# A change to a kernel

A Trainium2 kernel in Tile. Each change is traced through the code before it is run; then its result is given, and at the end why.

## The inputs

The reference program's inputs, by name, type and shape:

~~~text
x: float32 [32, 100, 256]
ctx_1024: float32 [32, 361, 256]
L0_attn_Wq_down: float32 [256, 1024]
L0_attn_Wk_down: float32 [256, 1024]
L0_attn_Wv_down: float32 [256, 1024]
L0_attn_Wq_up_c: float32 [64, 8]
L0_attn_Wq_up_e: float32 [64, 8]
L0_attn_Wk_up_c: float32 [64, 8]
L0_attn_Wk_up_e: float32 [64, 8]
L0_attn_Wv_up: float32 [64, 16]
L0_attn_Wc: float32 [256, 256]
L0_xattn_Wq: float32 [256, 256]
L0_xattn_bq: float32 [256]
L0_xattn_Wk: float32 [256, 256]
L0_xattn_bk: float32 [256]
L0_xattn_Wv: float32 [256, 256]
L0_xattn_bv: float32 [256]
L0_xattn_Wo: float32 [256, 256]
L0_xattn_bo: float32 [256]
L0_ffn_gate_w: float32 [64, 256]
L0_ffn_gate_b: float32 [64]
L0_ffn_w1: float32 [64, 176, 256]
L0_ffn_w2: float32 [64, 256, 176]
L0_ffn_w3: float32 [64, 176, 256]
L0_ffn_ws1: float32 [352, 256]
L0_ffn_ws2: float32 [256, 352]
L0_ffn_ws3: float32 [352, 256]
L1_attn_Wq: float32 [256, 256]
L1_attn_bq: float32 [256]
L1_attn_Wk: float32 [256, 256]
L1_attn_bk: float32 [256]
L1_attn_Wv: float32 [256, 256]
L1_attn_bv: float32 [256]
L1_attn_Wo: float32 [256, 256]
L1_attn_bo: float32 [256]
L1_xattn_Wqkv: float32 [768, 256]
L1_xattn_Wout: float32 [256, 256]
L1_xattn_b_out: float32 [256]
L1_xattn_Wgate: float32 [256, 256]
L1_xattn_b_gate: float32 [256]
L1_xattn_gamma: float32 [256]
L1_xattn_beta: float32 [256]
L1_ffn_norm1_w: float32 [256]
L1_ffn_w1: float32 [1024, 256]
L1_ffn_act_scale: float32 [1]
L1_ffn_act_bias: float32 [1]
L1_ffn_norm2_w: float32 [1024]
L1_ffn_w2: float32 [256, 1024]
~~~

## The kernel

This version passes the check below. Parts that the changes do not touch are left out, as marked.

~~~python
import math
from contextlib import ExitStack
import numpy as np
import concourse.bass as bass
import concourse.tile as tile
from concourse import mybir
from concourse._compat import with_exitstack
from concourse.masks import make_identity
F32 = mybir.dt.float32
BF16 = mybir.dt.bfloat16
I32 = mybir.dt.int32
U32 = mybir.dt.uint32
AF = mybir.ActivationFunctionType
ALU = mybir.AluOpType
AX = mybir.AxisListType
PSUM = bass.MemoryType.PSUM
DRAM = bass.MemoryType.DRAM
B, T, D = 32, 100, 256
S = 361
GB = 2
NG = B // GB
GT = GB * T
NTOK = B * T
KC = D // 128
H16 = 16
R46 = 46
E, TOPK, CAP = 64, 6, 128
# ... lines 28 to 32 left out
CH = 121
CHW = (121, 121, 119)
NEG = -1.0e30
# ... lines 36 to 78 left out
    def tile(self, tag, make, size=1, long=False):
        r = Ref(self.tags[tag], make)
        r.size, r.long = size, long
        r.order = r.tag.made
        r.tag.made += 1
        return r
    def op(self, eng, cost, fn, r=(), w=(), pri=0, lat=0.0, alloc=(), slack=0.0):
        o = Op()
        o.eng, o.cost, o.lat, o.fn, o.pri, o.i = eng, cost, lat, fn, pri, len(self.ops)
        o.deps, o.outs, o.end = {}, [], None
        o.slack = slack
        o.alloc = [ref for ref in alloc if ref.first is None]
        o.uses = {}
        for refs, writes in ((r, False), (w, True)):
            for x in refs:
                ref, key = x if isinstance(x, tuple) else (x, None)
                for k, p, wr in ref.touch:
                    if (wr or writes) and (k is None or key is None or k == key) and p is not o:
                        o.deps[p] = True
                if ref.make is not None and ref.first is None and ref not in o.alloc:
                    o.alloc.append(ref)
                if ref.first not in (None, o):
                    o.deps.setdefault(ref.first, False)
                if ref not in o.uses:
                    o.uses[ref] = True
                    ref.left += 1
                if writes and key is None:
                    ref.touch = [(None, o, True)]
                else:
                    ref.touch.append((key, o, writes))
        for ref in alloc:
            if ref.first not in (None, o):
                o.deps.setdefault(ref.first, False)
        for ref in o.alloc:
            if ref not in o.uses:
                o.uses[ref] = True
                ref.left += 1
            ref.first = o
        for p in o.deps:
            p.outs.append(o)
        self.ops.append(o)
        return o
# ... lines 121 to 215 left out
def tile_decoder(ctx: ExitStack, tc: tile.TileContext, d, out):
    nc = tc.nc
    const = ctx.enter_context(tc.tile_pool(name="const", bufs=1))
    dram = ctx.enter_context(tc.tile_pool(name="dram", bufs=1, space=DRAM))
    wd = ctx.enter_context(tc.tile_pool(name="wd", bufs=2, space=DRAM))
# ... lines 221 to 232 left out
    def table(pool, name, eng=None):
        return load(pool, name, list(d[name].shape), d[name], eng)
    ident = const.tile([128, 128], F32, name="ident")
    make_identity(nc, ident)
# ... lines 237 to 242 left out
    tables = [dram.tile([E * NTOK, 2], F32, tag=f"tab{k}", name=f"tab{k}") for k in range(TOPK)]
    x_dram = dram.tile([NTOK + CAP, D], F32, name="x_dram")
    y_dram = [dram.tile([NTOK + CAP, D], F32, tag=f"y{i}", name=f"y{i}") for i in range(2)]
    heads = lambda t: t.rearrange("p (h c) -> p h c", c=16)
    wide = lambda t, n: t.unsqueeze(2).broadcast_to([t.shape[0], t.shape[1], n])
    kT2 = lambda t: t.rearrange("p (k t) -> p k t", k=KC)
    def mm(cols, n, width=1, bf16=False):
        if bf16:
            return n * max(0.42e-3 * cols / n + 3e-3, 0.07) + 0.03
        one = max(1.68e-3 * cols / n + 8e-3, 0.2)
        if width > 1:
            one = {2: 0.11, 3: 0.068, 4: max(0.42e-3 * cols / n, 0.054)}[width]
        return n * one + 0.03
    class Kit:
        def __init__(self, sb, ps, step, **margins):
            self.fl, self.sb, self.pri, self.made = Flow(step, **margins), sb, 0, {}
            self.fl.banks("ps", 8)
            self.banks = ps.tile([128, 8, 512], F32, name="banks")
            def warm(t, n):
                t = t if len(t.shape) == 2 else t[:, 0, :]
                for _ in range(n):
                    nc.tensor.matmul(t[:, 0:256], lhsT=onesw[:, 0:128], rhs=onesw, start=True, stop=True,
                                     skip_group_check=True)
            self.fl.warm = warm
        def op(self, eng, cost, fn, r=(), w=(), pri=None, **k):
            return self.fl.op(eng, cost, fn, r, w, pri=self.pri if pri is None else pri, **k)
        def V(self, tag, shape, bufs=2, dtype=F32):
            if tag not in self.fl.tags:
                self.fl.tag(tag, bufs)
            n = self.fl.tags[tag].bufs
            return self.fl.tile(
                tag, lambda: self.sb.tile(shape, dtype, tag=tag, name=tag, bufs=n))
# ... lines 275 to 285 left out
        def P1(self, long=False):
            return self.fl.tile("ps", lambda b: self.banks[:, b, :], long=long)
        def P4(self):
            return self.fl.tile("ps", lambda b: self.banks[:, b : b + 4, :], 4)
        def P2(self):
            return [self.fl.tile("ps", lambda b: self.banks[:, b : b + 2, :], 2) for _ in "01"]
        def pow_of(self, r, n):
            self.op("POOL", 0.4 + 0.16 * n, lambda: nc.gpsimd.tensor_tensor(
                r[:, 0:n], r[:, 0:n], mhalf[0 : r.t.shape[0], 0:n], ALU.pow), w=[r])
        def norm(self, tag, srcs, dsts, eps, more=()):
            n, m = len(srcs), len(more)
            mv, r = self.V(f"mv{tag}", [T, n, 8]), self.V(f"rs{tag}", [T, n + m])
            nr = self.V(f"nr{tag}", [T, n + m])
            def stats():
# ... lines 300 to 310 stand in the diff
                    nc.gpsimd.tensor_scalar(nr.t, r.t, mv[:, 0, 0:1], -1.0, ALU.mult, ALU.mult)
                else:
                    nc.gpsimd.tensor_tensor(nr.t, r.t, mv[:, :, 0], ALU.mult)
                    nc.gpsimd.tensor_scalar(nr.t, nr.t, -1.0, None, ALU.mult)
            self.op("POOL", 0.3 * min(n, 2), shift, r=[r, mv], w=[nr])
            for i, (o, ref) in reversed(list(enumerate(list(dsts) + list(more)))):
                x, xr = srcs[min(i, n - 1)]
# ... lines 318 to 320 left out
    def transposes(dst, src, n=KC):
        for k in range(n):
            nc.tensor.transpose(
                dst[:, k * T : (k + 1) * T], src[:, k * 128 : (k + 1) * 128], ident[0:T, 0:T])
    def dense(dst, lhs, w):
        lhs = lhs.t if isinstance(lhs, Ref) else lhs
        n = lhs.shape[1]
        for k in range(n):
            nc.tensor.matmul(dst, lhsT=lhs[:, k, :], rhs=w[:, k, :], start=(k == 0), stop=(k == n - 1))
    def attend(po, vs, Ps, first, last):
        for r in range(4):
            for j in range(4):
                nc.tensor.matmul(
                    po[32 * j : 32 * j + 32, r * T : (r + 1) * T],
                    lhsT=vs[:, 4 * r + j, :], rhs=Ps[j // 2][0 : vs.shape[0], j % 2, r, :],
                    start=(first and r == 0), stop=last, skip_group_check=True)
    def compact(k, pos, odd, sgd, b=None):
        oo = lambda: odd.t if b is None else odd[:, :, b, :]
        so = lambda: sgd.t if b is None else sgd[b]
        for j in range(4):
            k.op("SP", 0.5, lambda j=j: nc.sync.dma_start(
                oo().rearrange("(r j) c n -> j c r n", j=4)[j], pos[32 * j : 32 * j + 16, :, :]),
                r=[pos], w=[(odd, (b, j))], lat=2.2)
        k.op("SP", 0.5, lambda: nc.sync.dma_start(
            so().rearrange("(r j) n -> j r n", j=4),
            pos.t.rearrange("(j q) r n -> j q r n", q=32)[:, 16, :, :]),
            r=[pos], w=[(sgd, b)], lat=2.2)
    def maxrows(k, nmx, qpad, key, cols):
        p, nmT = k.P1(), k.V("nmT", [H16, T], 3)
        k.op("PE", 0.25, lambda: nc.tensor.transpose(p[0:H16, 0:T], nmx.t, ident[0:T, 0:T]),
             r=[nmx], w=[p], alloc=[nmT])
        k.op("ACT", 0.25, lambda: nc.scalar.activation(nmT.t, p[0:H16, 0:T], AF.Copy),
             r=[p], w=[nmT])
        for r in range(4):
            k.op("SP", 0.5, lambda r=r: nc.sync.dma_start(
                qpad.t.rearrange("(j q) r n -> j q r n", q=32)[:, 16, r, cols],
                nmT[4 * r : 4 * r + 4, :]), r=[nmT], w=[(qpad, (key, r))], lat=2.2)
    ps0 = ExitStack()
    psa = ps0.enter_context(tc.tile_pool(name="psa", bufs=4, space=PSUM))
    def bank(name):
        return psa.tile([128, 512], F32, tag="a", name=name)
    phase0 = ExitStack()
    cA = phase0.enter_context(tc.tile_pool(name="cA", bufs=1))
    cB = ctx.enter_context(tc.tile_pool(name="cB", bufs=1, side="right"))
    wqk0 = cA.tile([128, KC, 4, 128], F32, name="wqk0")
    wv0 = cA.tile([128, KC, D], F32, name="wv0")
    with tc.tile_pool(name="prep0", bufs=2) as prep:
        for i, (nm, up, n) in enumerate((("wqd", "upq", 32), ("wkd", "upk", 32), ("wvd", "upv", 32))):
            wdn = prep.tile([128, 8, D], F32, tag="wd", name=nm)
# ... lines 370 to 398 stand in the diff
        later[stage].append(lambda: nc.sync.dma_start(t, src))
        return t
    def d2(stage, pool, name):
        n = d[name].shape[1]
        return defer(stage, pool, name, [128, KC, n], d[name].rearrange("(k p) n -> p k n", p=128))
    def dcol(stage, pool, name):
        return defer(stage, pool, name, [128, KC], d[name].rearrange("(k p) -> p k", p=128))
    def drow(stage, pool, name, parts, n=D):
        src = d[name].rearrange("(o n) -> o n", o=1).broadcast_to([parts, n])
# ... lines 408 to 410 left out
    spread2, wc0 = dtable("a", cA, "spread2"), d2("a", cA, "wc")
    wqx, wkx, wvx, wox = (d2("x", cA, n) for n in ("wqx", "wkx", "wvx", "wox"))
    bqx, bkx, bvx = (dcol("x", cA, n) for n in ("bqx", "bkx", "bvx"))
    box = drow("x", cA, "box", T)
    pairmask = dtable("x", cA, "pairmask")
    gwT, gb = d2("r", cA, "gwT"), drow("r", cA, "gate_b", T, E)
    ws13 = d2("s", cA, "ws13")
    ws2 = cA.tile([128, 3, D], F32, name="ws2")
# ... lines 419 to 422 left out
    bvl_ = cA.tile([128, KC, T], F32, name="bvl_")
    strict_ = cA.tile([T, T], F32, name="strict_")
    nc.gpsimd.memset(strict_, 1.0)
    nc.gpsimd.affine_select(
        out=strict_, in_=strict_, compare_op=ALU.is_gt, fill=0.0, base=0,
        pattern=[[1, T]], channel_multiplier=-1)
    strict, onesb = (cA.tile([T, T], BF16, name=n) for n in ("strict", "onesb"))
    nc.vector.tensor_copy(strict, strict_)
    nc.vector.memset(onesb, 1.0)
    ex_i = cA.tile([T, E], I32, name="ex_i")
    nc.gpsimd.iota(ex_i, pattern=[[1, E]], base=0, channel_multiplier=0)
    ex = cA.tile([T, E], F32, name="ex")
    nc.vector.tensor_copy(ex, ex_i)
    tok_i = cA.tile([T, B], I32, name="tok_i")
    nc.gpsimd.iota(tok_i, pattern=[[T, B]], base=-NTOK, channel_multiplier=1)
    tok = cA.tile([T, B], F32, name="tok")
    nc.vector.tensor_copy(tok, tok_i)
    slot_i = cA.tile([CAP, 1], I32, name="slot_i")
    nc.gpsimd.iota(slot_i, pattern=[[0, 1]], base=0, channel_multiplier=1)
    slotno = cA.tile([CAP, 1], F32, name="slotno")
    nc.vector.tensor_copy(slotno, slot_i)
    zero = cA.tile([128, 2 * CAP], F32, name="zero")
    nc.vector.memset(zero, 0.0)
    for k in range(TOPK):
        nc.scalar.dma_start(
            tables[k].rearrange("(e t) o -> e t o", e=E)[:, 0:CAP, :],
            zero[0:E].rearrange("e (t o) -> e t o", o=2))
    nc.scalar.dma_start(x_dram[NTOK : NTOK + CAP, :], zero)
    nc.scalar.dma_start(y_dram[0][NTOK : NTOK + CAP, :], zero)
    taken = cA.tile([T, E], BF16, name="taken")
# ... lines 453 to 475 left out
        for o, nm in enumerate(("bout", "bgate"))]
# ... lines 477 to 480 left out
    def constants(k):
# ... lines 482 to 485 left out
        k.op("DVE", 0.5, lambda: nc.vector.tensor_scalar(ws2, ws2, 0.5, None, ALU.mult),
             w=[refs["s"]])
# ... lines 488 to 495 left out
        k.op("DVE", 0.43, lambda: nc.vector.tensor_tensor(box, p[0:T, 0:D], box, ALU.add),
             r=[p], w=[refs["x"]])
        k.op("SP", 0.5, lambda: nc.sync.dma_start(
            y_dram[1].rearrange("(a p) n -> p a n", p=128),
            zero.unsqueeze(1).broadcast_to([128, (NTOK + CAP) // 128, D])), w=[yd[1]], lat=12.0,
            pri=3)
        return refs
    PIECES = [(i, j) for i in range(2) for j in range(2)]
    def prepare(k, step):
# ... lines 505 to 507 left out
        if step < 8:
            i, j = PIECES[step % 4]
            nm, dst, nk = names[i]
# ... lines 511 to 517 left out
                k.op("DVE", 1.2, lambda: nc.vector.tensor_reduce(
                    s[:, j : j + 1], wf.t, AX.X, ALU.add, apply_absolute_value=True),
                    r=[wf], w=[(s, j)])
                if j == 1:
                    p = k.P1()
                    k.op("PE", 0.3, lambda: nc.tensor.matmul(
                        p[:, 0:2], lhsT=ones, rhs=s[:, 0:2], start=True, stop=True),
                        r=[s], w=[p])
# ... lines 526 to 535 left out
                k.op("DVE", 0.8, lambda: nc.vector.tensor_scalar(
                    wf.t, wf.t, s[:, 3:4], MAGIC, ALU.mult, ALU.add), r=[s], w=[wf])
                k.op("DVE", 0.8, lambda: nc.vector.tensor_scalar(
                    wf.t, wf.t, MAGIC + 1.0, MAGIC - 1.0, ALU.min, ALU.max), w=[wf])
                k.op("DVE", 0.8, lambda: nc.vector.tensor_scalar(
                    out, wf.t, MAGIC, None, ALU.subtract), r=[wf])
# ... lines 542 to 544 left out
        for t, nm in ((wraw, "wout"), (wg, "wgateT")):
# ... lines 546 to 554 left out
        for m in range(KC):
            p = k.P1()
            k.op("PE", mm(512, 2), lambda m=m, p=p: dense(
                p[:, 0:D], wraw[:, :, m * 128 : (m + 1) * 128], wg.t), r=[wraw, wg], w=[p])
            k.op("DVE", 0.42, lambda m=m, p=p: nc.vector.tensor_copy(
                wog[:, m, D : 2 * D], p[:, 0:D]), r=[p])
        p = k.P1()
        k.op("PE", mm(512, 2), lambda p=p: dense(p[0:T, 0:D], bl.t, wg.t), r=[bl, wg], w=[p])
        k.op("DVE", 0.42, lambda p=p: nc.vector.tensor_tensor(
            bog[:, D : 2 * D], bog[:, D : 2 * D], p[0:T, 0:D], ALU.add),
            r=[p, k.refs["1"]])
    def pair(k, u):
        op, V, P1, P4, C = k.op, k.V, k.P1, k.P4, k.refs
        bs = range(GB)
        bT = lambda b: slice(b * T, (b + 1) * T)
        Xs = [V("x", [T, D], 8) for b in bs]
        xr = [(lambda x=x: x.t, x) for x in Xs]
        xT, cR = V("xT", [128, KC, GT], 3), V("cR", [128, KC, 4, GB, 2, R46])
        op("SP", 0.5, lambda: nc.sync.dma_start(
            xT.t, d["xT"][u].rearrange("(k p) t -> p k t", p=128)), w=[xT], lat=3.0, slack=SLACK)
        for b in bs:
# ... lines 576 to 581 left out
        pmain, prot, ttmp = P1(), P1(), [V("tmp", [128, GT]) for _ in "eo"]
        for p, c0, dst in ((prot, 2, [er] + ttmp), (pmain, 0, [sp])):
# ... lines 584 to 586 left out
            op("PE", mm(4 * GT, 4), project, r=[xT], w=[p], alloc=dst)
        op("ACT", 0.5, lambda p=pmain: nc.scalar.activation(
            sp.t.rearrange("p c n -> p (c n)"), p[:, 0 : 2 * GT], AF.Copy), r=[pmain], w=[sp])
        overb = lambda t: t.unsqueeze(1).broadcast_to([128, GB, T])
        byb = lambda t: t.rearrange("p (b t) -> p b t", b=GB)
        part = lambda i, p=prot: byb(p[:, i * GT : (i + 1) * GT])
        for i in range(2):
            op("DVE", 0.37, lambda i=i: nc.vector.tensor_tensor(
                byb(er[:, i, :]), part(i), overb(rot0[2 * i]), ALU.mult), r=[prot], w=[(er, i)])
            op("DVE", 0.37, lambda i=i: nc.vector.tensor_tensor(
                byb(ttmp[i].t), part(1 - i), overb(rot0[2 * i + 1]), ALU.mult), r=[prot], w=[ttmp[i]])
            op("POOL", 0.6, lambda i=i: nc.gpsimd.tensor_tensor(
# ... lines 599 to 605 left out
                dd.t[w, 8:16].rearrange("(o i) h n -> (i h) o n", o=2),
                er[64 * w : 64 * w + 64, :, :]), r=[er], w=[(dd, 1 + w)], lat=2.2)
        qpad, kpad = k.ring("qpad", pads0[0]), k.ring("kpad", pads0[1])
        for w, pad in enumerate((qpad, kpad)):
            for j in range(4):
                op("SP", 0.5, lambda w=w, j=j, pad=pad: nc.sync.dma_start(
                    pad[32 * j : 32 * j + 16, :, :],
# ... lines 613 to 618 stand in the diff
            op("PE", mm(2 * D, 2), lambda b=b, p=p: dense(p[0:T, 0:D], xT[:, :, bT(b)], wv0),
# ... lines 620 to 651 stand in the diff
            op("ACT", 0.5, lambda po=po, pos=pos: nc.scalar.activation(
                pos.t, po[:, 0 : 4 * T].rearrange("p (r t) -> p r t", r=4), AF.Copy),
                r=[po], w=[pos])
            compact(k, pos, odd, sgd, b)
        od, sg = V("od", [128, KC, GT]), V("sg", [GB * H16, T])
        op("SP", 0.5, lambda: nc.sync.dma_start(
            sg.t, sgd.t.rearrange("b h n -> (b h) n")), r=[sgd], w=[sg], lat=2.2)
        op("SP", 0.5, lambda: nc.sync.dma_start(
            od.t, odd.t.rearrange("(m h) c b n -> (h c) m (b n)", m=KC)), r=[odd], w=[od], lat=2.2)
        op("DVE", 0.8, lambda: nc.vector.reciprocal(sg.t, sg.t), w=[sg])
        p, yT = P1(), V("yT", [128, KC, GT])
        def spreads(p=p):
            for m in range(KC):
                for b in bs:
# ... lines 666 to 668 left out
        op("PE", mm(4 * T, 4), spreads, r=[sg, C["a"]], w=[p], alloc=[yT])
        op("DVE", 0.58, lambda p=p: nc.vector.tensor_tensor(
            yT.t, od.t, kT2(p[:, 0 : KC * GT]), ALU.mult), r=[p, od], w=[yT])
        def residual(lhs, w, cost, dsts, srcs, c):
            for b in bs:
                p = P1()
                op("PE", cost, lambda b=b, p=p: dense(p[0:T, 0:D], lhs[:, :, bT(b)], w),
                   r=[lhs, c], w=[p])
                op("DVE", 0.43, lambda b=b, p=p: nc.vector.tensor_tensor(
                    dsts[b].t, srcs[b].t, p[0:T, 0:D], ALU.add), r=[p, srcs[b]], w=[dsts[b]])
        def turned(tag):
            p, t = P1(), V(tag, [128, KC, GT])
            def turn():
                for b in bs:
                    for kk in range(KC):
                        c = (kk * GB + b) * T
                        nc.tensor.transpose(
                            p[:, c : c + T], Xs[b][:, kk * 128 : (kk + 1) * 128], ident[0:T, 0:T])
            op("PE", 0.7, turn, r=Xs, w=[p], alloc=[t])
            op("ACT", 0.5, lambda: nc.scalar.activation(
                t.t, kT2(p[:, 0 : KC * GT]), AF.Copy), r=[p], w=[t])
            return t
        residual(yT, wc0, mm(2 * D, 2), Xs, Xs, C["a"])
        k.norm("a", xr, xr, 1e-5)
        x1 = turned("x1")
        for b in bs:
            op("POOL", 0.73, lambda b=b: nc.gpsimd.tensor_tensor(
                Xs[b].t, Xs[b].t, box, ALU.add), r=[C["x"]], w=[Xs[b]])
        QT, KT = V("QT", [128, 2, GT]), V("KT", [128, 2, GB * R46])
# ... lines 698 to 701 left out
        op("PE", mm(4 * GT, 4), queries, r=[x1, C["x"]], w=[p], alloc=[QT])
        def biased(p=p):
            for c in range(2):
                nc.scalar.activation(QT[:, c, :], p[:, c * GT : (c + 1) * GT], AF.Identity,
                                     bias=bqx[:, c : c + 1], scale=SC32)
        op("ACT", 0.66, biased, r=[p, C["x"]], w=[QT])
        p = P1()
        n = GB * R46
        def keys(p=p):
            for c in range(2):
                for kk in range(KC):
                    for j in range(4):
                        h = 4 * c + j
                        nc.tensor.matmul(
                            p[32 * j : 32 * j + 32, c * n : (c + 1) * n].rearrange(
                                "p (b i) -> p b i", b=GB),
                            lhsT=wkx[:, kk, 32 * h : 32 * h + 32], rhs=cR[:, kk, j, :, c, :],
                            start=(c == 0 and kk == 0), stop=(kk == KC - 1), skip_group_check=True)
        op("PE", mm(16 * n, 16, 3), keys, r=[cR, C["x"]], w=[p], alloc=[KT])
        def kbias(p=p):
            for c in range(2):
                nc.scalar.activation(KT[:, c, :], p[:, c * n : (c + 1) * n], AF.Identity,
                                     bias=bkx[:, c : c + 1])
        op("ACT", 0.5, kbias, r=[p, C["x"]], w=[KT])
        ps = P4()
        sv = lambda: ps[0:T, :, 0 : GB * 2 * R46].rearrange("p j (h i) -> p j h i", i=R46)
        full = [T, 4, 2 * GB, R46]
        def xscores():
            for b in bs:
                for c in range(2):
                    for j in range(4):
                        n = R46 if 4 * c + j == 0 else R46 - 1
                        o = (b * 2 + c) * R46
                        nc.tensor.matmul(
                            ps[0:T, j, o : o + n], lhsT=QT[32 * j : 32 * j + 32, c, bT(b)],
                            rhs=KT[32 * j : 32 * j + 32, c, b * R46 : b * R46 + n],
                            start=True, stop=True)
        P, nm = V("Px", full), V("nm", [T, 4, 2 * GB])
        op("DVE", 0.25, lambda: nc.vector.memset(sv()[:, :, :, 45:46], NEG), r=[QT, KT], w=[ps],
           alloc=[P, nm])
        op("PE", mm(16 * R46, 16, 2), xscores, r=[QT, KT], w=[ps])
# ... lines 743 to 756 stand in the diff
            def turn(p=p, h=h):
                for jj in range(2):
                    for b in bs:
                        c = (jj * GB + b) * T
                        nc.tensor.transpose(
                            p[0:92, c : c + T],
                            P[:, 2 * h + jj, 2 * b : 2 * b + 2, :].rearrange("p c i -> p (c i)"),
                            ident[0:T, 0:T])
            op("PE", 0.7, turn, r=[P], w=[p], alloc=[pT])
            op("ACT", 0.5, lambda p=p, h=h: nc.scalar.activation(
                pT[:, 2 * h : 2 * h + 2, :, :].rearrange("p j b t -> p (j b t)"),
                p[0:92, 0 : 4 * T], AF.Copy), r=[p], w=[(pT, h)])
        p = P1()
        def values(p=p):
            for j in range(4):
                for b in bs:
# ... lines 773 to 780 left out
        op("DVE", 0.69, lambda p=p: nc.vector.tensor_tensor(
            Vx.t.rearrange("p j b c -> p (j b) c"), p[0:92, :].rearrange("p (i c) -> p i c", c=64),
            pairmask.unsqueeze(1).broadcast_to([92, 4 * GB, 64]), ALU.mult), r=[p, C["x"]], w=[Vx])
        p, OT = P1(), V("OT", [128, 2, GT])
        def xattend(p=p):
            for h in range(2):
                for b in bs:
# ... lines 788 to 792 left out
        op("PE", mm(8 * T, 8, 2), xattend, r=[Vx, pT], w=[p], alloc=[OT])
        op("ACT", 0.5, lambda p=p: nc.scalar.activation(
            OT.t, kT2(p[:, 0 : 2 * GT]), AF.Copy), r=[p], w=[OT])
        residual(OT, wox, mm(2 * D, 2), Xs, Xs, C["x"])
        k.norm("b", xr, xr, 1e-5)
        x2 = turned("x2")
        for b in bs:
# ... lines 800 to 802 left out
        p = P1()
        def logits(p=p):
            for b in bs:
                dense(p[0:T, b * E : (b + 1) * E], x2[:, :, bT(b)], gwT)
        op("PE", 0.8, logits, r=[x2, C["r"]], w=[p])
        lg = lambda p=p: p[0:T, 0 : GB * E].rearrange("p (b e) -> p b e", e=E)
        bce = lambda t: t.unsqueeze(2).broadcast_to([T, GB, E])
# ... lines 810 to 846 stand in the diff
                nc.tensor.matmul(o, lhsT=strict, rhs=sel[:, b, :], start=True, stop=False)
                nc.tensor.matmul(o, lhsT=onesb, rhs=taken, start=False, stop=True)
# ... lines 849 to 872 stand in the diff
                    out=tables[kk],
# ... lines 874 to 879 stand in the diff
            def up(i=i, cw=cw, p=p):
                for w in range(2):
                    o = w * SI + i * 128
                    dense(p[0:cw, w * GT : (w + 1) * GT], ws13[:, :, o : o + cw], x2.t)
            op("PE", mm(4 * GT, 4), up, r=[x2, C["s"]], w=[p], alloc=[th, hT])
            op("ACT", 0.33, lambda p=p, th=th, cw=cw: nc.scalar.activation(
                th[0:cw], p[0:cw, 0:GT], AF.Tanh, scale=0.5), r=[p], w=[th])
            op("DVE", 0.36, lambda p=p, th=th, cw=cw: nc.vector.scalar_tensor_tensor(
                th[0:cw], th[0:cw], 1.0, p[0:cw, 0:GT], ALU.add, ALU.mult), r=[p], w=[th])
            op("DVE", 0.36, lambda i=i, p=p, th=th, cw=cw: nc.vector.tensor_tensor(
                hT[0:cw, i, :], th[0:cw], p[0:cw, GT : 2 * GT], ALU.mult),
                r=[p, th], w=[(hT, i)])
        zs = [V("z", [T, D]) for b in bs]
        for b in bs:
            p = P1()
            def down(b=b, p=p):
                for i, cw in enumerate(SW):
                    nc.tensor.matmul(p[0:T, 0:D], lhsT=hT[0:cw, i, bT(b)], rhs=ws2[0:cw, i, :],
                                     start=(i == 0), stop=(i == 2))
            op("PE", mm(3 * D, 3), down, r=[hT, C["s"]], w=[p], alloc=[zs[b]])
            op("DVE", 0.43, lambda b=b, p=p: nc.vector.tensor_tensor(
                zs[b].t, Xs[b].t, p[0:T, 0:D], ALU.add), r=[p, Xs[b]], w=[zs[b]])
        for b in bs:
# ... lines 903 to 905 left out
    def slots(k):
        half = TOPK // 2
        parts = [k.V(n, [E, half, CAP, 2], 1) for n in ("oh", "prod")]
        slot, sv = k.V("s", [E, CAP, 2]), k.V("e", [CAP, 2, E])
        sidx, sw = k.V("sidx", [CAP, E], 1, I32), k.V("sw", [CAP, E], 1)
        for kk in range(TOPK):
            k.op("SP", 0.5, lambda kk=kk: nc.sync.dma_start(
                parts[kk // half][:, kk % half, :, :],
                tables[kk].rearrange("(e t) o -> e t o", e=E)[:, 0:CAP, :]),
                r=[(tb, kk)], w=[(parts[kk // half], kk)], lat=2.5)
        k.op("DVE", 0.65, lambda: nc.vector.tensor_tensor(
            parts[0].t, parts[0].t, parts[1].t, ALU.add), r=[parts[1]], w=[parts[0]])
        k.op("DVE", 0.9, lambda: nc.vector.tensor_reduce(
            slot.t, parts[0].t.rearrange("p k c o -> p c o k"), AX.X, ALU.add),
            r=[parts[0]], w=[slot])
        p = k.P1()
        def turn():
            for o in range(2):
                nc.tensor.transpose(p[0:CAP, o * E : (o + 1) * E], slot[:, :, o], ident[0:E, 0:E])
        k.op("PE", 0.4, turn, r=[slot], w=[p])
        def indices():
            nc.vector.tensor_scalar(sw.t, p[0:CAP, E : 2 * E], 0.5, None, ALU.mult)
            nc.vector.tensor_scalar(
                sv[:, 0, :], p[0:CAP, 0:E], 0.0, slotno, ALU.is_equal, ALU.mult)
            nc.vector.tensor_scalar(sv[:, 1, :], p[0:CAP, 0:E], float(NTOK), None, ALU.add)
            nc.vector.tensor_tensor(sidx.t, sv[:, 0, :], sv[:, 1, :], ALU.add)
        k.op("DVE", 0.9, indices, r=[p], w=[sidx, sw, sv])
        return sidx, sw
    def expert(k, e, sidx, sw):
        op, V, P1 = k.op, k.V, k.P1
        other = e % 2
        w13, w2e = V("P", [128, KC, 2 * IM], 4), V(("pT", "hT")[other], [IC, 2, D])
# ... lines 938 to 942 left out
        op("POOL", 1.0, lambda: nc.gpsimd.indirect_dma_start(
# ... lines 944 to 966 left out
        op("DVE", 0.43, lambda p=p: nc.vector.scalar_tensor_tensor(
            he.t, he.t, 1.0, p[0:IC, 0 : 2 * CAP].rearrange("p (i c) -> p i c", i=2),
            ALU.add, ALU.mult), r=[p], w=[he])
        op("DVE", 0.43, lambda p=p: nc.vector.tensor_tensor(
            he.t, he.t, p[0:IC, 2 * CAP : 4 * CAP].rearrange("p (i c) -> p i c", i=2), ALU.mult),
            r=[p], w=[he])
# ... lines 973 to 985 left out
    with phase0:
# ... lines 987 to 990 left out
        with tc.tile_pool(name="wa", bufs=2) as wa, tc.tile_pool(
            name="psl0", bufs=1, space=PSUM) as ps, tc.manual_schedule():
# ... lines 993 to 1005 left out
    def sequence(kit, i):
        op, V, W, ring, P1, P4 = kit.op, kit.V, kit.W, kit.ring, kit.P1, kit.P4
# ... lines 1008 to 1022 left out
        op("POOL", 0.25, lambda: nc.gpsimd.tensor_scalar(
            cr.t, cst[:, :, 1], 1e-5, None, ALU.add), r=[cst], w=[cr])
# ... lines 1025 to 1059 left out
            op("DVE", 0.53, lambda o=o, p=p: nc.vector.tensor_tensor(
                kc[:, o, :], p[:, 0:S], cosk1, ALU.mult), r=[p], w=[(kc, o)])
            op("DVE", 0.53, lambda o=o, p=p: nc.vector.tensor_tensor(
                ks[:, o, :], p[:, 0:S], sink1, ALU.mult), r=[p], w=[(ks, o)])
        op("POOL", 0.96, lambda: nc.gpsimd.tensor_tensor(
            kc[:, 0, :], kc[:, 0, :], ks[:, 1, :], ALU.subtract), r=[(ks, 1)], w=[(kc, 0)])
        op("POOL", 0.96, lambda: nc.gpsimd.tensor_tensor(
            kc[:, 1, :], kc[:, 1, :], ks[:, 0, :], ALU.add), r=[(ks, 0)], w=[(kc, 1)])
        kpad = ring("kpad", kpads)
# ... lines 1069 to 1099 left out
        op("POOL", 0.73, lambda: nc.gpsimd.tensor_tensor(XR.t, XR.t, xb.t, ALU.add),
           r=[xb], w=[XR])
# ... lines 1102 to 1112 left out
        op("DVE", 0.69, lambda p=p: nc.vector.tensor_tensor(qk[0:T, :], p[0:T, :], bqkl, ALU.add),
           r=[p], w=[qk])
# ... lines 1115 to 1120 left out
        op("DVE", 0.42, lambda p=p: nc.vector.tensor_tensor(vv.t, p[0:T, 0:D], bvl, ALU.add),
           r=[p], w=[vv])
        op("POOL", 0.73, lambda: nc.gpsimd.tensor_tensor(XR.t, XR.t, bol, ALU.add), w=[XR])
# ... lines 1124 to 1132 left out
            op("DVE", 0.69, lambda: nc.vector.scalar_tensor_tensor(
                pd.t, qk[0:T, :], 1e-6, p[0:T, :], ALU.add, ALU.mult), r=[p, qk], w=[pd])
            op("DVE", 0.69, lambda: nc.vector.tensor_reduce(
                dst(p), heads(pd.t), AX.X, ALU.add), r=[pd], w=[out or p])
# ... lines 1137 to 1140 left out
        op("POOL", 1.06, lambda: nc.gpsimd.tensor_tensor(
            heads(qf[0:T, :]), heads(qk[0:T, :]), wide(si.t, 16), ALU.mult), r=[qk, si], w=[qf])
# ... lines 1143 to 1146 left out
        op("DVE", 0.2, lambda p=p: nc.vector.tensor_scalar(
            p[0:T, 16:32], p[0:T, 16:32], -1.0, 1.0, ALU.max, ALU.min), w=[(p, 1)])
# ... lines 1149 to 1151 left out
        op("PE", 0.3, lambda p=p: nc.tensor.matmul(
            p[0:T, 0:H16], lhsT=ones[0:T, 0:T], rhs=cc.t, start=True, stop=True), r=[cc], w=[p])
# ... lines 1154 to 1218 left out
        qpad = ring("qpad", qpads)
# ... lines 1220 to 1223 left out
        nmx = V("nmx", [T, H16])
        for r in range(4):
            p = kit.P2()
            def scores(r=r, p=p):
                for j in range(4):
                    rg = slice(32 * j, 32 * j + 16)
                    nc.tensor.matmul(
                        p[j // 2][0:T, j % 2, 0:S], lhsT=qpad[rg, r, :], rhs=kpad[rg, r, :],
                        start=True, stop=True,
                    )
            op("PE", mm(4 * S, 4, 4), scores, r=[(qpad, (0, j)) for j in range(4)] + [kpad],
               w=p, alloc=[nmx])
            for o, p in enumerate(p):
                op("DVE", 0.86, lambda r=r, o=o, p=p: nc.vector.tensor_reduce(
                    nmx[:, 4 * r + 2 * o : 4 * r + 2 * o + 2], p[0:T, :, 0:S], AX.X, ALU.max,
                    negate=True), r=[p], w=[(nmx, (r, o))])
        maxrows(kit, nmx, qpad, 1, slice(0, T))
        po, pos = P1(True), V("pos", [128, 4, T])
        for c, cw in enumerate(CHW):
            st, Ps = kit.P2(), [V("P", [CH, 2, 4, T], 6) for half in range(2)]
            def keyscores(c=c, cw=cw, st=st):
                for r in range(4):
                    for j in range(4):
                        rg = slice(32 * j, 32 * j + 17)
# ... lines 1248 to 1359 left out
        op("POOL", 2.1, lambda: nc.gpsimd.tensor_tensor(hn.t, h.t, n2w, ALU.mult), r=[h], w=[hn])
# ... lines 1361 to 1371 left out
        op("PE", mm(8 * D, 8, bf16=True), down, r=[xi2], w=[p])
# ... lines 1373 to 1377 left out
    with tc.tile_pool(name="wb", bufs=2) as wb:
        NK, NQ, NV = 3, 3, 2
        kpads = [wb.tile([128, 4, S], F32, name=f"kpad{i}", bufs=1) for i in range(NK)]
        qpads = [wb.tile([128, 4, T], F32, name=f"qpad{i}", bufs=1) for i in range(NQ)]
# ... lines 1382 to 1389 left out
        for t in xgs:
            nc.scalar.activation(t[:, D : 2 * D], bog[:, D : 2 * D], AF.Copy)
        with tc.tile_pool(name="psl1", bufs=1, space=PSUM) as ps, tc.manual_schedule():
            k = Kit(wb, ps, 9.0, cross=0.2, late=1.0)
            for i in range(B):
                k.pri = i
# ... lines 1396 to 1402 left out
def _constants():
# ... lines 1404 to 1406 left out
    a = np.concatenate((a, a), axis=-1)
    for n, o in (("e", 0), ("o", 1)):
        for nm, f1 in (("cos", np.cos), ("sin", np.sin)):
            c[nm + n] = np.tile(np.repeat(f1(a[:, o::2]).T, 16, axis=0), (2, 1)).astype(f)
    a = _angles(S, 16).astype(np.float64)
    cos, sin = np.tile(np.cos(a).T.astype(f), (16, 1)), np.tile(np.sin(a).T.astype(f), (16, 1))
# ... lines 1413 to 1419 stand in the diff
    s = np.zeros((GB, 16, GB, 256), f)
    for b in range(GB):
        s[b, :, b] = c["spread"]
    c["spread2"] = s.reshape(GB * 16, GB, 2, 128)
    pos = np.arange(128, dtype=f)
    dist = np.abs(pos[None, :] - pos[:, None])
# ... lines 1426 to 1435 left out
def _layout(i):
# ... lines 1437 to 1439 left out
    a["xT"] = x.reshape(NG, GT, D).transpose(0, 2, 1)
    a["ctx"] = ctx
    r = np.zeros((B, R46 * 8, D), ctx.dtype)
    r[:, :S] = ctx
    r = r.reshape(NG, GB, R46, 2, 4, D).transpose(0, 5, 4, 1, 3, 2)
    a["ctxR"] = r.reshape(NG, D, 4 * GB * 2 * R46)
# ... lines 1446 to 1471 left out
    a["w13T"] = w.reshape(E, KC, 128, 2 * IM).transpose(0, 2, 1, 3).reshape(E, 128, -1)
    w = g("w2").transpose(0, 2, 1)
    a["w2T"] = w.reshape(E, 2, IC, D).transpose(0, 2, 1, 3).reshape(E, IC, -1)
# ... lines 1475 to 1509 left out
~~~

## The check

Each version is built for the chip and then run in the instruction-level simulator with its race detector on. The run must end, and the outputs must be finite and agree with the reference within bounds. A version can fail by a data race, a semaphore race, a deadlock, NaN or inf, wrong values, a read of memory that it has not written, or a refusal by the build. The simulator fills memory that was never written with NaN and refuses most reads of bytes that still belong to an earlier tile. Tile gives a tile its slot at its first write; tiles of one tag take their slots in the order in which the code first writes them, while other ready work may be reordered; a deadlock over slots is found when the kernel is built.

## Change 1, to the kernel above

~~~diff
--- before.py
+++ after.py
@@ -300,11 +300,11 @@
                 for i, (x, _) in enumerate(srcs):
                     nc.vector.bn_stats(mv[:, i, 2:8], x())
                     nc.vector.bn_aggr(mv[:, i, 0:2], mv[:, i, 2:8])
-                nc.vector.tensor_scalar(r[:, 0:n], mv[:, :, 1], eps, None, ALU.add)
+                    nc.vector.tensor_scalar(r[:, i : i + 1], mv[:, i, 1:2], eps, None, ALU.add)
                 if m:
                     nc.vector.tensor_scalar(
                         r[:, 1:2], mv[:, 0, 1:2], 1.0 + eps, eps * eps, ALU.mult, ALU.add)
-            self.op("DVE", 0.62 * n + 0.16 + 0.15 * m, stats, r=[x for _, x in srcs], w=[mv, r])
+            self.op("DVE", 0.77 * n + 0.15 * m, stats, r=[x for _, x in srcs], w=[mv, r])
             self.pow_of(r, n + m)
             def shift():
                 if n == 1:
@@ -370,29 +370,30 @@
             nc.sync.dma_start(wdn, d[nm].rearrange("(h p) c -> p h c", p=128))
             u = prep.tile([128, 32], F32, tag="up", name=up)
             nc.sync.dma_start(u, d[up])
+            p, e = bank("weff"), prep.tile([128, 2 * D], F32, tag="e", name="weff_rows")
+            for hp in range(8):
+                nc.tensor.matmul(
+                    p[32 * (hp % 4) : 32 * (hp % 4) + 32, hp // 4 * D : hp // 4 * D + D],
+                    lhsT=u, rhs=wdn[:, hp, :], start=True, stop=True, skip_group_check=True)
+            nc.scalar.activation(e, p, AF.Copy)
+            p = bank("wturn")
             for k in range(KC):
-                p = bank("weff")
-                for hp in range(8):
-                    nc.tensor.matmul(
-                        p[:, hp * n : (hp + 1) * n], lhsT=wdn[:, hp, k * 128 : (k + 1) * 128],
-                        rhs=u, start=True, stop=True)
+                for hg in range(2):
+                    c = hg * D + k * 128
+                    nc.tensor.transpose(
+                        p[:, k * D + hg * 128 : k * D + hg * 128 + 128], e[:, c : c + 128], ident)
+            for k in range(KC):
                 if i == 2:
-                    nc.vector.tensor_copy(wv0[:, k, :], p[:, 0:D])
+                    nc.vector.tensor_copy(wv0[:, k, :], p[:, k * D : (k + 1) * D])
                     continue
-                v = p[:, 0:D].rearrange("p (h q l) -> p q h l", h=8, q=16, l=2)
+                v = p[:, k * D : (k + 1) * D].rearrange("p (h q l) -> p q h l", h=8, q=16, l=2)
                 for dst, q0, q1 in ((wqk0[:, k, i, :], 0, 8), (wqk0[:, k, 2, 64 * i : 64 * i + 64], 8, 12),
                                     (wqk0[:, k, 3, 64 * i : 64 * i + 64], 12, 16)):
                     nc.vector.tensor_scalar(
                         dst.rearrange("p (q h l) -> p q h l", q=q1 - q0, h=8), v[:, q0:q1],
                         (SC16, 1.0)[i], None, ALU.mult)
     rot0 = [table(cA, n) for n in ("cose", "sine", "coso", "sino")]
-    identb = cA.tile([T, T], BF16, name="identb")
-    nc.vector.tensor_copy(identb, ident[0:T, 0:T])
-    masks = []
-    for i, n in enumerate(("causal", "causalT")):
-        t, mb = table(cA, n), cA.tile([T, 4, T], BF16, name=f"mask{i}")
-        nc.vector.tensor_copy(mb, t.unsqueeze(1).broadcast_to([T, 4, T]))
-        masks.append(mb.rearrange("p r t -> p (r t)"))
+    causal = table(cA, "causal")
     later = {"a": [], "x": [], "r": [], "s": [], "1": []}
     def defer(stage, pool, key, shape, src):
         t = pool.tile(shape, F32, tag=key, name=key)
@@ -613,6 +614,7 @@
                     dd.t[w].rearrange("q (r j) n -> j q r n", j=4)[j]),
                     r=[(dd, 0), (dd, 1 + w)], w=[(pad, (0, j))], lat=2.2)
         chans = [(qpad, (0, j)) for j in range(4)]
+        byhead = lambda p: p[0:T, :, 0 : 4 * T].rearrange("t j (r k) -> t j r k", r=4)
         odd, sgd = k.W("odd0", [H16, 16, GB, T]), k.W("sgd0", [GB, H16, T])
         for b in bs:
             vpad, p = k.ring("vpad", vpads0), P1()
@@ -620,32 +622,35 @@
                r=[xT], w=[p], alloc=[vpad])
             op("ACT", 0.4, lambda p=p, vpad=vpad: nc.scalar.activation(
                 vpad[:, :, 0:16], heads(p[0:T, 0:D]), AF.Copy), r=[p], w=[vpad])
-            def scores(p, mask, rows, lhs, rhs, b=b):
-                for j in range(4):
-                    nc.tensor.matmul(p[j // 2][0:T, j % 2, 0 : 4 * T], lhsT=identb, rhs=mask,
-                                     start=True, stop=False, skip_group_check=True)
+            def scores(p, rows, lhs, rhs, b=b):
                 for r in range(4):
                     for j in range(4):
                         rg = slice(32 * j, 32 * j + rows)
                         nc.tensor.matmul(
                             p[j // 2][0:T, j % 2, r * T : (r + 1) * T], lhsT=lhs[rg, r, bT(b)],
-                            rhs=rhs[rg, r, bT(b)], start=False, stop=True, skip_group_check=True)
+                            rhs=rhs[rg, r, bT(b)], start=True, stop=True)
             p, nmx = k.P2(), V("nmx0", [T, H16])
-            op("PE", mm(16 * T, 16, 4) + 1.0, lambda p=p, b=b, f=scores: f(p, masks[0], 16, qpad, kpad, b),
+            op("PE", mm(16 * T, 16, 4), lambda p=p, b=b, f=scores: f(p, 16, qpad, kpad, b),
                r=chans + [(kpad, (0, j)) for j in range(4)], w=p, alloc=[nmx])
             for i, p in enumerate(p):
+                op("DVE", 0.93, lambda p=p: nc.vector.tensor_tensor(
+                    byhead(p), byhead(p), causal.unsqueeze(1).unsqueeze(1).broadcast_to(
+                        [T, 2, 4, T]), ALU.add), w=[p])
                 op("DVE", 0.95, lambda p=p, nmx=nmx, i=i: nc.vector.tensor_reduce(
                     nmx.t.rearrange("t (r j) -> t j r", j=4)[:, 2 * i : 2 * i + 2, :],
-                    p[0:T, :, 0 : 4 * T].rearrange("t j (r k) -> t j r k", r=4),
-                    AX.X, ALU.max, negate=True), r=[p], w=[(nmx, i)])
+                    byhead(p), AX.X, ALU.max, negate=True), r=[p], w=[(nmx, i)])
             maxrows(k, nmx, qpad, (1, b), bT(b))
             st, Ps = k.P2(), [V("P", [T, 2, 4, T], 4) for i in range(2)]
-            op("PE", mm(16 * T, 16, 4) + 1.0, lambda p=st, b=b, f=scores: f(p, masks[1], 17, kpad, qpad, b),
+            op("PE", mm(16 * T, 16, 4), lambda p=st, b=b, f=scores: f(p, 17, kpad, qpad, b),
                r=chans + [(qpad, ((1, b), r)) for r in range(4)] + [kpad], w=st, alloc=Ps)
             for i, P in enumerate(Ps):
                 op("ACT", 0.85, lambda i=i, st=st, P=P: nc.scalar.activation(
                     P.t.rearrange("p j r t -> p j (r t)"), st[i][0:T, :, 0 : 4 * T], AF.Exp),
                     r=[st[i]], w=[P])
+                op("POOL", 1.9, lambda P=P: nc.gpsimd.affine_select(
+                    out=P.t.rearrange("p j r t -> p (j r) t"),
+                    in_=P.t.rearrange("p j r t -> p (j r) t"), compare_op=ALU.is_ge, fill=0.0,
+                    base=0, pattern=[[0, 8], [1, T]], channel_multiplier=-1), w=[P])
             po, pos = P1(), V("pos", [128, 4, T])
             op("PE", mm(16 * T, 16, 3), lambda po=po, vpad=vpad, Ps=Ps: attend(
                 po, vpad.t, Ps, True, True), r=[vpad] + Ps, w=[po], alloc=[pos])
@@ -743,14 +748,14 @@
         bc = lambda t: t.t.unsqueeze(3).broadcast_to(full)
         op("DVE", 0.93, lambda: nc.vector.tensor_reduce(nm.t, sv(), AX.X, ALU.max, negate=True),
            r=[ps], w=[nm])
-        op("DVE", 0.93, lambda: nc.vector.tensor_tensor(P.t, sv(), bc(nm), ALU.add),
-           r=[ps, nm], w=[P])
-        op("ACT", 0.83, lambda: nc.scalar.activation(P.t, P.t, AF.Exp), w=[P])
+        op("DVE", 0.93, lambda: nc.vector.tensor_tensor(sv(), sv(), bc(nm), ALU.add),
+           r=[nm], w=[ps])
+        op("ACT", 0.83, lambda: nc.scalar.activation(sv(), sv(), AF.Exp), w=[ps])
         rs = V("rsx", [T, 4, 2 * GB])
-        op("DVE", 0.92, lambda: nc.vector.tensor_reduce(rs.t, P.t, AX.X, ALU.add), r=[P], w=[rs])
+        op("DVE", 0.92, lambda: nc.vector.tensor_reduce(rs.t, sv(), AX.X, ALU.add), r=[ps], w=[rs])
         op("DVE", 0.26, lambda: nc.vector.reciprocal(rs.t, rs.t), w=[rs])
-        op("DVE", 0.93, lambda: nc.vector.tensor_tensor(P.t, P.t, bc(rs), ALU.mult),
-           r=[rs], w=[P])
+        op("DVE", 0.93, lambda: nc.vector.tensor_tensor(P.t, sv(), bc(rs), ALU.mult),
+           r=[rs, ps], w=[P])
         pT, Vx = V("pT", [92, 4, GB, T]), V("Vx", [92, 4, GB, 64])
         for h in range(2):
             p = P1()
@@ -810,37 +815,37 @@
         pr, sm = V("pr", [T, GB, E]), V("sm", [T, 2, GB])
         def shifted():
             nc.vector.tensor_reduce(sm[:, 0, :], lg(), AX.X, ALU.max, negate=True)
-            nc.vector.tensor_tensor(pr.t, lg(), bce(sm[:, 0, :]), ALU.add)
-        op("DVE", 0.6, shifted, r=[p], w=[pr, sm])
-        op("ACT", 0.27, lambda: nc.scalar.activation(pr.t, pr.t, AF.Exp), w=[pr])
-        def normalised():
-            nc.vector.tensor_reduce(sm[:, 1, :], pr.t, AX.X, ALU.add)
+            nc.vector.tensor_tensor(lg(), lg(), bce(sm[:, 0, :]), ALU.add)
+        op("DVE", 0.6, shifted, w=[p, sm], alloc=[pr])
+        op("ACT", 0.27, lambda lg=lg: nc.scalar.activation(lg(), lg(), AF.Exp), w=[p])
+        def normalised(lg=lg):
+            nc.vector.tensor_reduce(sm[:, 1, :], lg(), AX.X, ALU.add)
             nc.vector.reciprocal(sm[:, 1, :], sm[:, 1, :])
-            nc.vector.tensor_tensor(pr.t, pr.t, bce(sm[:, 1, :]), ALU.mult)
-        op("DVE", 0.75, normalised, w=[pr, sm])
+            nc.vector.tensor_tensor(pr.t, lg(), bce(sm[:, 1, :]), ALU.mult)
+        op("DVE", 0.75, normalised, r=[p], w=[pr, sm])
         bi = V("bi", [T, GB, E])
         op("POOL", 0.45, lambda: nc.gpsimd.tensor_tensor(
             bi.t, pr.t, gb.unsqueeze(1).broadcast_to([T, GB, E]), ALU.add), r=[pr, C["r"]], w=[bi])
         t8, i8 = V("t8", [T, GB, 8]), V("i8", [T, GB, 8], 2, U32)
-        idx = V("idx", [T, GB, TOPK])
+        p = P1()
+        idx = lambda p=p: p[0:T, GB * E : GB * (E + TOPK)].rearrange("p (b k) -> p b k", b=GB)
         def top():
             for b in bs:
                 nc.vector.max(t8[:, b, :], bi[:, b, :])
                 nc.vector.max_index(i8[:, b, :], t8[:, b, :], bi[:, b, :])
-            nc.vector.tensor_copy(idx.t, i8[:, :, 0:TOPK])
-        op("DVE", 1.2, top, r=[bi], w=[t8, i8, idx])
+            nc.vector.tensor_copy(idx(), i8[:, :, 0:TOPK])
+        op("DVE", 1.2, top, r=[bi], w=[t8, i8, (p, "i")])
         oh, prod = (V(n, [T, GB, TOPK, E], 1) for n in ("oh", "prod"))
         sel = V("sel", [T, GB, E], 2, BF16)
         f4 = [T, GB, TOPK, E]
         op("DVE", 0.96, lambda: nc.vector.tensor_tensor(
             oh.t, ex.unsqueeze(1).unsqueeze(1).broadcast_to(f4),
-            idx.t.unsqueeze(3).broadcast_to(f4), ALU.is_equal), r=[idx], w=[oh])
+            idx().unsqueeze(3).broadcast_to(f4), ALU.is_equal), r=[(p, "i")], w=[oh])
         def chosen():
             with nc.allow_low_precision("zeros and a single one"):
                 nc.vector.tensor_reduce(
                     sel.t, oh.t.rearrange("p b k e -> p b e k"), AX.X, ALU.add)
         op("DVE", 1.5, chosen, r=[oh], w=[sel])
-        p = P1()
         for b in bs:
             def rank(b=b, p=p):
                 o = p[0:T, b * E : (b + 1) * E]
@@ -849,24 +854,22 @@
             op("PE", 0.2, rank, r=[sel, tk], w=[(p, b)])
             op("POOL", 0.33, lambda b=b: nc.gpsimd.tensor_tensor(
                 taken, taken, sel[:, b, :], ALU.add), r=[sel], w=[tk])
-        pos, ww = V("posr", [T, GB, TOPK]), V("ww", [T, GB, TOPK])
+        pos, tw = V("posr", [T, GB, TOPK]), V("tw", [T, GB, TOPK, 2])
         op("DVE", 0.96, lambda p=p: nc.vector.tensor_tensor(
             prod.t, oh.t, p[0:T, 0 : GB * E].rearrange("p (b e) -> p b e", e=E).unsqueeze(2)
-            .broadcast_to(f4), ALU.mult), r=[oh, p], w=[prod])
+            .broadcast_to(f4), ALU.mult), r=[oh] + [(p, b) for b in bs], w=[prod])
         op("DVE", 0.96, lambda: nc.vector.tensor_reduce(pos.t, prod.t, AX.X, ALU.add),
            r=[prod], w=[pos])
         op("POOL", 1.75, lambda: nc.gpsimd.tensor_tensor(
             oh.t, oh.t, pr.t.unsqueeze(2).broadcast_to(f4), ALU.mult), r=[pr], w=[oh])
-        op("DVE", 0.96, lambda: nc.vector.tensor_reduce(ww.t, oh.t, AX.X, ALU.add),
-           r=[oh], w=[ww])
-        tw, tix = V("tw", [T, GB, TOPK, 2]), V("tix", [T, GB, TOPK], 2, I32)
-        def lists():
-            nc.vector.tensor_copy(
-                tw[:, :, :, 0],
-                tok[:, u * GB : (u + 1) * GB].unsqueeze(2).broadcast_to([T, GB, TOPK]))
-            nc.vector.tensor_copy(tw[:, :, :, 1], ww.t)
-            nc.vector.scalar_tensor_tensor(tix.t, idx.t, float(NTOK), pos.t, ALU.mult, ALU.add)
-        op("DVE", 0.6, lists, r=[ww, idx, pos], w=[tw, tix])
+        op("DVE", 0.96, lambda: nc.vector.tensor_reduce(tw[:, :, :, 1], oh.t, AX.X, ALU.add),
+           r=[oh], w=[(tw, 1)])
+        op("ACT", 0.25, lambda: nc.scalar.activation(
+            tw[:, :, :, 0], tok[:, u * GB : (u + 1) * GB].unsqueeze(2).broadcast_to([T, GB, TOPK]),
+            AF.Copy), w=[(tw, 0)])
+        tix = V("tix", [T, GB, TOPK], 2, I32)
+        op("DVE", 0.2, lambda: nc.vector.scalar_tensor_tensor(
+            tix.t, idx(), float(NTOK), pos.t, ALU.mult, ALU.add), r=[(p, "i"), pos], w=[tix])
         for b in bs:
             for kk in range(TOPK):
                 op("POOL", 1.3, lambda b=b, kk=kk: nc.gpsimd.indirect_dma_start(
@@ -874,6 +877,8 @@
                     out_offset=bass.IndirectOffsetOnAxis(ap=tix[:, b, kk : kk + 1], axis=0),
                     in_=tw[:, b, kk, :], in_offset=None),
                     r=[tw, tix], w=[(tb, kk)], lat=2.0)
+        if u >= NG - 2:
+            k.pri = NG + 0.3
         hT = V("hT", [128, 3, GT])
         for i, cw in enumerate(SW):
             p, th = P1(), V("th", [128, GT])
@@ -1413,7 +1418,6 @@
     c["cosk1"], c["sink1"] = cos, sin
     c["cosq1"], c["sinq1"] = cos[:, :T] * f(SC16), sin[:, :T] * f(SC16)
     c["causal"] = np.where(np.tril(np.ones((T, T), bool)), f(0), f(NEG)).astype(f)
-    c["causalT"] = np.ascontiguousarray(c["causal"].T)
     c["pairmask"] = np.kron(np.eye(2), np.ones((R46, 32))).astype(f)
     c["headmask"] = (np.kron(np.eye(8), np.ones((16, 16))) * (T / 2)).astype(f)
     c["spread"] = np.kron(np.eye(16), np.ones((1, 16))).astype(f)
~~~

### Trace

1. Hunks, in order.
 - `norm`: the eps add moves into the per-source loop, touching `r[:, i : i + 1]` and `mv[:, i, 1:2]`.
 - Prep: up/down product in one PSUM bank of tag "a", copied to new tile `e` (pool prep, [128, 512]), then four transposes into a second bank.
 - `identb` and `masks` go; `causal` [T, T] F32 stays in cA.
 - Layer-0 scores: mask matmuls removed; DVE add in PSUM; POOL `affine_select` on `P` after Exp.
 - Cross attention: shift and Exp in place in `ps` (4 banks); only the product goes to `P`.
 - Router: softmax in the logits bank; `idx` moves to columns 128..139 of the rank bank.
 - Lists: `ww` gone; `tw` is filled by a DVE reduce (key 1) and an ACT copy (key 0).
 - `k.pri = NG + 0.3` for the last two pairs; `causalT` leaves the constants.

2. Norm. For n=2 the trips write `r[:, 0:1]` and `r[:, 1:2]`; with n=1, m=1, trip 0 writes column 0 and the `if m` line writes `r[:, 1:2]`. Every column of [T, n+m] is written before `pow_of`. Closed.

3. Prep: is the layout the same as before? Trip hp=0: `lhsT=u` [128, 32], rhs `wdn[:, 0, :]` [128, 256], output [32, 256] at partitions 0..31, columns 0..255. hp=3: partitions 96..127, columns 0..255. hp=4: partitions 0..31, columns 256..511. hp=7: partitions 96..127, columns 256..511. All 128x512 values are written before `nc.scalar.activation(e, p, AF.Copy)`.
 For k=1, hg=1: c = 256+128 = 384, source `e[:, 384:512]`, target columns 256+128 = 384..511. Target column k*256 + hg*128 + 32*(hp%4) + n equals k*256 + 32*hp + n, the old order `hp * n`. The read `p[:, k * D : (k + 1) * D]` finds it. Partition is c within block k, as before.

4. Does a later `start=True` in the same bank harm an earlier result? hp=4 clears bits in quadrant 0 after hp=0 wrote it. The Trainium skill's PSUM page says only bits are cleared, never data, and every product here is a single matmul. Column tiles of one bank in different partitions are allowed. One bank is exactly 2048 B. Closed.

5. Space: `e` adds 2 x 2048 B to prep, a pool confined to its `with`; cA shrinks. Growth is small.

6. Layer-0 scores. `lhsT=lhs[rg, r, bT(b)]` has 16 or 17 rows in row group j, and output `p[j // 2][0:T, j % 2, ...]`. j = 0, 1, 2, 3 map to four distinct banks, so different row tiles never share one. r = 0..3 gives columns 0..99, 100..199, 200..299, 300..399, each with its own start and stop. No accumulation depends on the removed mask matmul. The call `f(p, 16, qpad, kpad, b)` matches `scores(p, rows, lhs, rhs, b=b)`.

7. DVE add: `byhead(p)` is [T, 2, 4, T] from PSUM; `causal` broadcasts to the same shape from SBUF. One PSUM input, 4-byte output: legal. The shape has three free dims like `f4`. Partition is the query in this first product (`lhsT=qpad`), and `causal` is tril, rows being queries. Ordering: `w=[p]` follows the PE op and precedes the reduce with `r=[p]`. Binding: `lambda p=p` and `lambda p=p, nmx=nmx, i=i` hold their values although the loop rebinds `p`. Closed.

8. POOL select: in the second product `lhsT=kpad`, so partition is the key and t the query. Value = 0 + (-1)*partition + 0*a + 1*t = t - key; `is_ge` keeps key <= t. At key 0 all queries remain; at key 50, t >= 50; at key 99, only t = 99. This equals the old causalT. `P` is an SBUF tile, (j r) merges to 8 with T=100, matching `pattern=[[0, 8], [1, T]]`. `w=[P]` comes after Exp and before attend's `r=[vpad] + Ps`.

9. Can Exp overflow now that future keys are unmasked? The row added is minus the maximum over causal keys, so a future score may be positive after the shift. Infinity needs an excess near 88. Scores carry SC16, and the input scale is not printed. The select replaces such entries with `fill=0.0` instead of multiplying, so even an infinity would not reach `attend` or its sums. Kept values are at most 1. A small residual risk remains if an intermediate infinity is itself reported.

10. Cross attention. The memset writes column 45 of each group with NEG, the matmuls fill 45 or 46 columns, then shift (`r=[nm], w=[ps]`), Exp (`w=[ps]`), reduce (`r=[ps]`), product (`r=[rs, ps], w=[P]`). The chain is fully ordered. DVE takes one PSUM operand each time, all F32, and where the matmul fills 45 columns, column 45 becomes exp(very negative) = 0. `P` is still allocated at the memset, and its first write is now the product, before the transposes with `r=[P]`. The longer hold on four banks ends in ops that ask for no further bank; `rsx` has two slots. No cycle.

11. Router softmax. `lg = lambda p=p` keeps the logits bank after `p = P1()`. `shifted` has `w=[p, sm]`, evaluated while `p` is still that bank; Exp and `normalised` are registered before the rebind. The full write of `pr` comes in `normalised`, before `bi` reads it. Closed.

12. `idx` in PSUM: columns 128..139; ranks use 0..63 and 64..127. No overlap. `top` copies U32 to F32, a 4-byte write. Does `start=True` of `rank` destroy `idx`? By the same page it clears bits for the bank, not data, and matmul writes touch only their columns. DVE reads `idx()` later by plain access, which ignores the bits. rank b=0 closes with `stop=True` inside one op before b=1 starts.

13. Bank collisions: rank reads `sel`, which comes from `oh`, which read `(p, "i")`, so DVE has finished with the bank. `prod` lists both `(p, b)`; `tix` needs `pos`, after `prod`. The last use of the bank is `tix`, registered with `(p, "i")`, so the bank is not handed on early.

14. `warm` writes `t[:, 0:256]`, which would cover `idx`. Which bank it is given sits in the omitted scheduler. The printed memset into `ps` before `xscores` is the same situation: a warm matmul on a bank already filled by DVE would wipe column 45 there. That suggests only freshly allocated banks are warmed, and `rank` does not allocate. It remains the main unseen risk.

15. Bank hold: `top` takes the bank, then waits for `oh` (one slot), held by the previous pair. That pair already has its own rank bank and still needs `sel`, `posr`, `tw` and `tix`, two slots each, and `prod`, one slot; `tw` and `tix` are freed by DMAs. No circular wait appears.

16. Lists: reduce writes `tw[:, :, :, 1]`, ACT writes `tw[:, :, :, 0]` from `tok`, filled before the phase. The scatter has `r=[tw, tix]` with no key, so it depends on both. `tix` = idx*NTOK + pos, as before; tok keeps its -NTOK offset.

17. `k.pri` changes only priority; `deps` still binds each op. Uses of `causalT`, `idx` or `ww` in omitted lines are not visible; all printed ones are converted.

18. Weighing: no printed line yields a fault. The riskiest new access is `idx()` read by `tix` after the rank matmuls in the same bank, closed by disjoint columns and by `start=True` clearing bits only. Next come the warm matmuls and Exp without a mask. The forecast is a pass.

Verdict before the run: it passes the check (chance of passing: 85 in 100).

### Result

The version produced NaN or inf.

~~~text
NonfiniteError: dt.float32@banks_282_set:[[4096, 100], [512, 2], [1, 400]]_acted has 1 nonfinite elements, 0.00125%
~~~

## Trying a fix

Step 9 found this: one infinity among 100 x 2 x 400 = 80000 values (0.00125%) of the layer-0 Exp over `st[i]`, reported before `affine_select` replaces it. The scores need an upper bound before Exp; one far above the kept range leaves kept keys exact. The other changed softmaxes subtract full maxima.

~~~diff
--- before.py
+++ after.py
@@ -645,4 +645,7 @@
                r=chans + [(qpad, ((1, b), r)) for r in range(4)] + [kpad], w=st, alloc=Ps)
             for i, P in enumerate(Ps):
+                op("DVE", 0.93, lambda i=i, st=st: nc.vector.tensor_scalar(
+                    st[i][0:T, :, 0 : 4 * T], st[i][0:T, :, 0 : 4 * T], 60.0, None, ALU.min),
+                    w=[st[i]])
                 op("ACT", 0.85, lambda i=i, st=st, P=P: nc.scalar.activation(
                     P.t.rearrange("p j r t -> p j (r t)"), st[i][0:T, :, 0 : 4 * T], AF.Exp),
~~~

Exp now sees at most 60, about 1e26, which is finite in F32; causal scores sit at or below about zero, so the clamp leaves them alone, and the select still zeroes the rest. `w=[st[i]]` places the clamp after the score matmuls and before Exp. It takes no new tile or bank, but holds two banks through one more op. A later fault hidden by this stop, such as warm matmuls over `idx`, is the main remaining risk. Chance of passing: 84 in 100.

The patched version passed the check.

The run confirms that bounding the scores before Exp removes the nonfinite value and that the bound keeps the outputs within bounds; it was not run on a chip. The patch cures the fault: Exp can no longer overflow, and the change's move of the mask to `affine_select` stays. Its price is one more DVE pass over each half's scores in PSUM before Exp. No other printed place needs mending.

## Why change 1 failed

The row maximum is taken after `causal` is added, so its negative, carried into the second product through `maxrows` and `qpad`, bounds only the keys up to the query. Before the change `masks[1]` held every future exponent near -1e30. After it, Exp reads the scores of future keys unmasked, and one of them lay far enough above that maximum to overflow.

By the code, `fill=0.0` selects and does not multiply, so a chip would likely replace the inf before `attend`. The clamp would then change no output there; what it removes is the inf that the check refuses at the Exp.

The trace in hindsight. Step 9 asked the right question, "Can Exp overflow now that future keys are unmasked?", found the threshold near 88, and then judged it by the wrong test: that "even an infinity would not reach `attend`". The check as printed lists "NaN or inf" as a failure of its own, apart from wrong values, so the overwrite by `fill=0.0` could not settle the matter. Calling it a "small residual risk" had no support in the printed code: the input scale is not printed, and no printed line bounds the excess.

Steps 6 and 8 hold: no accumulation depends on the removed mask matmul, and the select keeps the pattern of causalT in the final `P`. Neither treats the range of the scores that Exp reads, which step 9 had to settle.

Step 18 then said that "no printed line yields a fault", which is false, and ranked `idx()` as the riskiest access, with Exp only after it. The patched version passed with `idx()` and the warm matmuls left as they were.

To carry over. When a mask moves from before Exp to after it, check that the subtracted maximum, or another bound, still keeps every element that Exp sees in range; if nothing does, Exp may overflow, and the simulator reports the inf at the Exp even where a later select discards the value.
